# A change to a kernel

A Trainium2 kernel in raw Bass. Each change is traced through the code before it is run; then its result is given, and at the end why.

## The kernel

This version passes the check below. Parts that the changes do not touch are left out, as marked.

~~~python
from contextlib import ExitStack
import concourse.bass as bass
from concourse import mybir
F32 = mybir.dt.float32
BF16 = mybir.dt.bfloat16
I32 = mybir.dt.int32
ALU = mybir.AluOpType
ACT = mybir.ActivationFunctionType
AX = mybir.AxisListType
P = 128
B = 8
S = 256
# ... lines 13 to 24 left out
        self.eng, self.sem, self.n = eng, sem, 0
# ... lines 26 to 29 left out
class Env:
    def __init__(self, nc, dram, ctx):
# ... lines 32 to 37 left out
        self.ps = ctx.enter_context(nc.psum_tensor("ps", [P, 8, BANK], F32))
        self.arena = ctx.enter_context(nc.sbuf_tensor("arena", [P, ARENA], F32))
        self.top = 0
    def take(self, shape, dt):
# ... lines 42 to 47 left out
        assert self.top + words <= ARENA, (self.top, words)
        view = self.arena[0:shape[0], self.top:self.top + words]
        self.top += words
# ... lines 51 to 57 left out
    def release(self, top):
        self.top = top
# ... lines 60 to 63 left out
        for name, rows, cols in pieces:
# ... lines 65 to 71 left out
class Stage:
# ... lines 73 to 76 left out
    def sb(self, name, shape, dt=F32):
        self.ctx.callback(self.env.release, self.env.top)
        return self.env.take(shape, dt)
    def sem(self, name):
        self.sems.append(self.nc.alloc_semaphore(f"{self.name}_{name}"))
        return self.sems[-1]
# ... lines 83 to 89 left out
    x_tok, x_feat, ident, ps = env.x_tok, env.x_feat, env.ident, env.ps
    with ExitStack() as ctx:
        st = Stage(env, ctx, "load")
# ... lines 93 to 112 left out
    x_tok, x_feat, branch, ident, ps = env.x_tok, env.x_feat, env.branch, env.ident, env.ps
    with ExitStack() as ctx:
        st = Stage(env, ctx, name)
# ... lines 116 to 166 left out
HM = 32
# ... lines 168 to 192 left out
    ps, x_feat = env.ps, env.x_feat
    W = m["W"]
    with ExitStack() as ctx:
        st = Stage(env, ctx, "mem_in")
# ... lines 197 to 301 left out
def memory_chunk(env, m, c):
    ps = env.ps
# ... lines 304 to 308 left out
    bank = lambda n, rows=HM, w=CH: ps[0:rows, n, :].rearrange("p (b t) -> p b t", t=w)
    with ExitStack() as ctx:
        st = Stage(env, ctx, f"chunk{c}")
# ... lines 312 to 388 left out
        def _(dve):
# ... lines 390 to 434 left out
            if not last:
# ... lines 436 to 443 left out
                for n in range(2):
                    got = ps[0:HM, 2 + n, :].rearrange("p (b r d) -> p b r d", r=2, d=HM)
                    tt(m["Wst"][:, n, :, :], upd[:, 0, n, :, :], got[:, :, 0, :], ALU.add)
                    ins = tt(m["Sst"][:, n, :, :], upd[:, 1, n, :, :], got[:, :, 1, :], ALU.add)
# ... lines 448 to 450 left out
    ps = env.ps
    W = m["W"]
    with ExitStack() as ctx:
        st = Stage(env, ctx, "mem_out")
# ... lines 455 to 494 left out
        st = Stage(env, ctx, "mem")
# ... lines 496 to 515 left out
WEIGHTS[1] = [("winT", P, D), ("b_in", P, D), ("g_res", P, 1), ("g_init", P, D), ("response", P, 2 * S),
              ("token_no", P, S), ("patch_no", P, 2), ("before", P, P), ("ones", P, P)]
def layout1(i, np):
# ... lines 519 to 524 left out
    return {"winT": np.asarray(i["L0_xattn_W_in"]).T, "b_in": rep(i["L0_xattn_b_in"]),
# ... lines 526 to 528 left out
            "before": (n[:, None] < n[None, :]).astype(np.float32), "ones": np.ones((P, P), np.float32)}
# ... lines 530 to 536 left out
def stage1(env):
    ps, x_feat, x_tok, branch = env.ps, env.x_feat, env.x_tok, env.branch
    with ExitStack() as ctx:
        st = Stage(env, ctx, "depool")
# ... lines 541 to 558 left out
        names = ("w_loaded", "lens_loaded", "ctx_loaded", "totals_ready", "offsets_ready", "hits_ready", "hits_used",
                 "ms_ready", "ms_scaled", "rms_ready", "u_ready", "s_ready", "s_copied", "wg_ready", "pick_ready",
# ... lines 561 to 570 left out
        def _(act):
# ... lines 572 to 583 left out
            act.activation(depooled[:, :, :], ps[:, 4:8, :].rearrange("p n (t d) -> p (n t) d", d=D), ACT.Copy
                           ).then_inc(s["s_copied"], 1)
# ... lines 586 to 644 left out
        def _(pe):
            pe.wait_ge(s["w_loaded"], 16)
            pe.wait_ge(s["totals_ready"], 1)
            pe.matmul(ps[:, 0, 0:B], W("before"), lens[:, 0:B], start=True, stop=True).then_inc(s["offsets_ready"], 1)
# ... lines 649 to 666 left out
            pe.wait_ge(s["s_copied"], 1)
# ... lines 668 to 706 left out
    nc, ps, x_feat, ident = env.nc, env.ps, env.x_feat, env.ident
    W = e["W"]
    with ExitStack() as ctx:
        st = Stage(env, ctx, "rank")
# ... lines 711 to 875 left out
    ps, x_feat, ident, branch = env.ps, env.x_feat, env.ident, env.branch
    W = e["W"]
    with ExitStack() as ctx:
        st = Stage(env, ctx, "mlp0")
# ... lines 880 to 945 left out
        st = Stage(env, ctx, "exp0")
# ... lines 947 to 970 left out
def stage3(env):
    ps, x_feat, ident, branch = env.ps, env.x_feat, env.ident, env.branch
    with ExitStack() as ctx:
        st = Stage(env, ctx, "linatt")
# ... lines 975 to 1037 left out
        def _(dve):
# ... lines 1039 to 1064 left out
            got = ps[:, :, :].rearrange("p b (w c) -> p (b w) c", w=2)
            link(ts(inv[:, 0, :, :], got[:, :, D:KVW], 1e-4, None, ALU.add))
            link(dve.reciprocal(inv[:, 1, :, :], inv[:, 0, :, :]))
            tt(con[:, :, :].rearrange("p t (h e) -> p t h e", e=HD1),
               got[:, :, 0:D].rearrange("p t (h e) -> p t h e", e=HD1),
# ... lines 1070 to 1079 left out
WEIGHTS[5] = [("wr", P, E1), ("br", P, E1), ("gate", P, EX * F1), ("up", P, EX * F1), ("down", FH, EX * 2 * D),
              ("spread", E1, E1 * FH), ("before", P, P), ("ones", P, P), ("restart", P, NT * E1)]
def layout5(i, np):
# ... lines 1083 to 1089 left out
    return {"wr": a("router_w"), "br": np.broadcast_to(a("router_b"), (P, E1)), "gate": cols("w_gate", "sw_gate"),
            "up": cols("w_up", "sw_up"), "down": down.reshape(FH, EX * 2 * D),
            "spread": np.repeat(np.eye(E1, dtype=f), FH, 1), "before": (n[:, None] < n[None, :]).astype(f),
            "ones": np.ones((P, P), f), "restart": restart.reshape(P, NT * E1)}
LAYOUT[5] = layout5
def route_top2(env, W, wt, wT):
    ps, x_feat, ident = env.ps, env.x_feat, env.ident
    with ExitStack() as ctx:
        st = Stage(env, ctx, "route")
        buf = lambda n: st.sb(n, [P, NT, E1])
        prob, rest, eq, seen, m1, both, weight = (buf(n) for n in
                                                  ("prob", "rest", "eq", "seen", "m1", "both", "weight"))
# ... lines 1102 to 1112 left out
        def _(pe):
# ... lines 1114 to 1118 left out
            pe.matmul(ps[:, 1, 0:E1 * NT], W("before"), by_e[:, :], start=True, stop=False)
# ... lines 1120 to 1171 left out
    ps, x_feat, ident, branch = env.ps, env.x_feat, env.ident, env.branch
# ... lines 1173 to 1179 left out
        st = Stage(env, ctx, "mlp1")
# ... lines 1181 to 1259 left out
class LongAttention:
    def __init__(self, st, nk, tiles, vd, q_of, k_of, v_of, out_of, unroll, head_col=None, stack=None, values=None):
        self.rows = stack or P
        self.values = values
        self.unroll = unroll
        self.env, self.nc, self.ps = st.env, st.nc, st.env.ps
# ... lines 1266 to 1313 left out
        for i, (c, rows) in enumerate(self.groups[g]):
# ... lines 1315 to 1323 left out
        for i, (c, rows) in enumerate(self.groups[g]):
# ... lines 1325 to 1335 left out
    def pe_rest(self, pe, u, k, ahead, before=True):
        ahead(0)
        self.pe_turn(pe, u, k, 0)
        if before:
# ... lines 1340 to 1342 left out
        if before:
# ... lines 1344 to 1365 left out
        for i, (c, rows) in enumerate(self.groups[g]):
# ... lines 1367 to 1370 left out
        for a, b, rows in spans:
# ... lines 1372 to 1463 left out
    def run_dve(self, dve, heads, new_head=None):
        self.start_dve(dve)
        def body(i, first):
            for j in range(self.unroll):
                h = i * self.unroll + j
                for qt in range(2):
                    u, k = 2 * h + qt, 2 * j + qt
                    before = not (first and k == 0)
# ... lines 1472 to 1479 left out
                    if before:
# ... lines 1481 to 1505 left out
        for t0, t1, rows in spans_of(self.n_full, self.rest, self.slots[0].shape[1]):
# ... lines 1507 to 1516 left out
def split_to_dram(env, name, chunks, rows, cols, stores, source=None, load=None):
    with ExitStack() as ctx:
        st = Stage(env, ctx, name)
# ... lines 1520 to 1575 left out
class KeyMajorAttention:
    def __init__(self, st, heads, hd, rows, lanes, tiles, nk, out_of):
        self.env, self.nc, self.ps = st.env, st.nc, st.env.ps
        self.heads, self.hd, self.rows, self.lanes, self.tiles, self.nk, self.out_of = (heads, hd, rows, lanes, tiles,
                                                                                       nk, out_of)
# ... lines 1581 to 1601 left out
        names = ("ones_ready", "v_loaded", "v_ready", "stacks_loaded", "s_ready", "s_free", "split_ready", "turned_max",
                 "rows_ready", "max_loaded", "st_ready", "exp_done", "pv_done", "o_copied", "back_turned", "out_done",
                 "bank_clear", "dve_own", "pool_own")
        self.sem = {n: st.sem(n) for n in names}
# ... lines 1606 to 1619 left out
        link = Chain(pool, s["pool_own"])
# ... lines 1621 to 1656 left out
    def pe_scores(self, pe, u):
# ... lines 1658 to 1660 left out
        c, rows = self.tiles[t]
# ... lines 1662 to 1671 left out
        ins.then_inc(s["st_ready"], 1)
# ... lines 1673 to 1676 left out
        rows = self.tiles[t][1]
# ... lines 1678 to 1740 left out
    def run_act(self, act):
# ... lines 1742 to 1745 left out
        for u in range(total):
            act.wait_ge(s["st_ready"], u + 1)
# ... lines 1748 to 1781 left out
    def dve_out(self, dve, link, g):
# ... lines 1783 to 1785 left out
        got = self.ps[:, 7, P:3 * P].rearrange("p (q h d) -> p q h d", q=2, h=4)
        link(dve.reciprocal(self.rsum[:, :, :], got[:, :, :, self.hd]))
        dve.tensor_tensor(self.out_of(b, h0).rearrange("p q (h d) -> p q h d", d=self.hd), got[:, :, :, 0:self.hd],
# ... lines 1789 to 1792 left out
        link = Chain(dve, s["dve_own"])
# ... lines 1794 to 1820 left out
def stage7(env):
# ... lines 1822 to 1826 left out
        st = Stage(env, ctx, "memory_mask")
# ... lines 1828 to 1852 left out
    with ExitStack() as inner:
# ... lines 1854 to 1862 left out
        def _(sp):
            def fetch(b):
# ... lines 1865 to 1867 left out
                if b >= 2:
                    sp.wait_ge(s["st_ready"], (b - 1) * att.per_batch * att.steps)
# ... lines 1870 to 1914 left out
        st = Stage(env, ctx, "wide_norm")
# ... lines 1916 to 1935 left out
                ins = dve.bn_aggr(moments[:, t, :], stats[:, t, :])
            link(ins)
            dve.tensor_scalar(rstd[:, :], moments[:, :, 1], 1e-6, None, ALU.add).then_inc(moments_ready, 1)
            dve.wait_ge(std_ready, 1)
            link(dve.reciprocal(rstd[:, :], std[:, :]))
            for t in range(NT):
                ins = dve.tensor_scalar(branch[:, t, :], branch[:, t, :], moments[:, t, 0:1], rstd[:, t:t + 1],
                                        ALU.subtract, ALU.mult)
            link(ins)
            dve.wait_ge(ln_loaded, 16)
            link(dve.tensor_tensor(branch[:, :, :], branch[:, :, :],
                                   ln[:, 0:1, :].to_broadcast([P, NT, D]), ALU.mult))
            dve.tensor_tensor(branch[:, :, :], branch[:, :, :], ln[:, 1:2, :].to_broadcast([P, NT, D]), ALU.add)
class WideSlots:
    LAG = 12
    UNITS = B * HP
    STEPS = 7
    SLOTS = UNITS * STEPS
    CHUNK_AT = {1: 0, 2: 1, 4: 2, 5: 3}
    def __init__(self):
        self.tiles = key_tiles([KN])
        cut = [0, 401, 801, 1201, SC]
        self.chunks = list(zip(cut[:-1], cut[1:]))
        self.first, self.end = -self.STEPS, self.SLOTS + self.LAG + 4
        self.index, self.act_count, self.dve_count = {}, {}, {}
        n = a = d = 0
        for s in range(self.first, self.end):
            for key in self.ring_of(s):
                self.index[key] = n
                n += 1
                if key[0] in ("q", "v", "bcast"):
                    a += 1
                    self.act_count[key] = a
                else:
                    d += 1
                    self.dve_count[key] = d
        self.order = sorted(self.index, key=self.index.get)
    def tiles_of(self, k):
        return range(2 * k, min(2 * k + 2, len(self.tiles)))
    def unit(self, s, lag=0):
        return (divmod(s - lag, self.STEPS) if 0 <= s - lag < self.SLOTS else None)
    def ring_of(self, s):
        u, k = divmod(s, self.STEPS)
        keys = []
        if u + 1 < self.UNITS and k == 0:
            keys.append(("q", u + 1))
        if 0 <= s < self.SLOTS and s % 14 < len(self.tiles):
            keys.append(("v", s // 14, s % 14))
        if u + 1 < self.UNITS and k in self.CHUNK_AT:
            keys.append(("k", u + 1, self.CHUNK_AT[k]))
        if k == 0 and 0 <= u - 1 < self.UNITS:
            keys.append(("turn", u - 1))
        if k == 1 and 0 <= u - 1 < self.UNITS:
            keys.append(("bcast", u - 1))
        last = s - self.LAG - 3 - 6
        if last >= 0 and last % (self.STEPS * HP) == self.STEPS * (HP - 1):
            keys.append(("out", last // (self.STEPS * HP)))
        return keys
def stage4(env):
    ps, branch, x_feat, ident = env.ps, env.branch, env.x_feat, env.ident
    with ExitStack() as ctx:
        st = Stage(env, ctx, "wide")
        plan = WideSlots()
        tiles, last_tile = plan.tiles, len(plan.tiles) - 1
        rest = tiles[-1][1]
        wt = st.sb("w", [P, slab_cols(WEIGHTS[4])])
        W = Pack(wt, WEIGHTS[4])
        ctxT = st.sb("ctxT", [P, 2, 2, SC])
        q = st.sb("q", [P, 2, S])
        kT = st.sb("kT", [P, 2, KN])
        sc = st.sb("sc", [P, 2, len(tiles), 2 * S])
        v = st.sb("v", [P, 2, len(tiles), 2 * P])
        top = st.sb("top", [P, 2, 2 * S])
        mx = st.sb("mx", [P, 4])
        mb = st.sb("mb", [P, 2, 2 * S])
        acc = st.sb("acc", [P, 2, 2 * S])
        inv = st.sb("inv", [P, S])
        oT = st.sb("oT", [P, HP, S])
        ones = st.sb("ones", [P, HW])
        w_loaded, ctx_loaded, null_moved = st.sem("w_loaded"), st.sem("ctx_loaded"), st.sem("null_moved")
# ... lines 2016 to 2021 stand in the diff
        def wait_copied(eng, key):
            if key in plan.act_count:
                eng.wait_ge(ring_act, plan.act_count[key])
            else:
                eng.wait_ge(ring_dve, plan.dve_count[key])
        @block.sync
        def _(sp):
            def fetch(b):
                if b >= 2:
                    sp.wait_ge(ring_ready, plan.index["v", 4 * (b - 2) + 3, last_tile] + 1)
                if b:
                    sp.wait_ge(ctx_loaded, 16 * b)
                sp.dma_start(ctxT[:, b % 2, :, :], env.dram["ctx_feat"][b].rearrange("(c p) s -> p c s", p=P)
                             ).then_inc(ctx_loaded, 16)
            sp.dma_start(wt[:, :], env.dram["w4"]).then_inc(w_loaded, 16)
            for n in range(2):
                sp.dma_start(v[rest - 1:rest, n, last_tile, :], env.dram["wide_null_v"]).then_inc(null_moved, 16)
            for b in range(B):
                fetch(b)
        @block.tensor
        def _(pe):
            def ring_bank(key):
                n = plan.index[key]
                if n >= 2:
                    wait_copied(pe, plan.order[n - 2])
                return n % 2
            def project(key):
                if key[0] == "q":
                    u = key[1]
                    bank = ring_bank(key)
                    return pe.matmul(ps[:, bank, 0:S], W("wq")[:, u % HP * P:u % HP * P + P],
                                     x_feat[:, u // HP * S:u // HP * S + S], start=True, stop=True)
                if key[0] == "k":
                    u, c = key[1:]
                    if u % HP == 0 and c == 0:
                        pe.wait_ge(ctx_loaded, 16 * (u // HP + 1))
                    bank = ring_bank(key)
                    lo, hi = plan.chunks[c]
                    for half in range(2):
                        ins = pe.matmul(ps[:, bank, 0:hi - lo],
                                        W("wk")[:, half * INNER + u % HP * P:half * INNER + u % HP * P + P],
                                        ctxT[:, u // HP % 2, half, lo:hi], start=(half == 0), stop=(half == 1))
                    return ins
                g, t = key[1:]
                bank = ring_bank(key)
                c0, rows = t * P, min(P, SC - t * P)
                for half in range(2):
                    ins = pe.matmul(ps[0:rows, bank, 0:2 * P], ctxT[:, g // 4 % 2, half, c0:c0 + rows],
                                    W("wv")[:, half * INNER + g % 4 * 2 * P:half * INNER + g % 4 * 2 * P + 2 * P],
                                    start=(half == 0), stop=(half == 1))
                return ins
            def scores(s, u, k):
                if k == 0:
                    wait_copied(pe, ("q", u))
# ... lines 2076 to 2081 stand in the diff
                        ins = pe.matmul(ps[0:rows, 2 + 2 * (s % 2) + e, t % 2 * S:(t % 2 + 1) * S],
                                        kT[e * HW:(e + 1) * HW, u % 2, c0:c0 + rows],
                                        q[e * HW:(e + 1) * HW, u % 2, :], start=True, stop=True)
                ins.then_inc(st_ready, 1)
            def values(s, u, k):
                if k == 0 and u >= 2:
                    pe.wait_ge(normed, u - 1)
                wait_copied(pe, ("v", u // 2, plan.tiles_of(k)[-1]))
                pe.wait_ge(exp_done, s + 1)
                for t in plan.tiles_of(k):
                    rows = tiles[t][1]
                    for e in range(2):
                        c0 = u % 2 * P + e * HW
                        ins = pe.matmul(ps[e * HW:(e + 1) * HW, 6 + u % 2, 0:S], v[0:rows, u // 2 % 2, t, c0:c0 + HW],
                                        sc[0:rows, u % 2, t, e * S:(e + 1) * S], start=(t == 0), stop=(t == last_tile))
                ins.then_inc(pv_done, 1)
            pe.wait_ge(w_loaded, 16)
            pe.wait_ge(null_moved, 32)
            pe.wait_ge(null_k_ready, 1)
            pe.wait_ge(ones_ready, 1)
            for s in range(plan.first, plan.end):
                if plan.unit(s):
                    scores(s, *plan.unit(s))
                if plan.unit(s, plan.LAG):
                    values(s - plan.LAG, *plan.unit(s, plan.LAG))
                for key in plan.ring_of(s):
                    if key[0] in ("q", "k", "v"):
                        project(key).then_inc(ring_ready, 1)
                    elif key[0] == "turn":
                        pe.wait_ge(folded, key[1] + 1)
                        bank = ring_bank(key)
                        for j in range(4):
                            ins = pe.transpose(ps[:, bank, j * P:(j + 1) * P], top[:, 0, j * P:(j + 1) * P], ident[:, :])
                        ins.then_inc(ring_ready, 1)
                    elif key[0] == "bcast":
                        wait_copied(pe, ("turn", key[1]))
                        bank = ring_bank(key)
                        for j in range(4):
                            ins = pe.matmul(ps[:, bank, j * P:(j + 1) * P], mx[:, j:j + 1].to_broadcast([P, P]),
                                            ident[:, :], start=True, stop=True)
                        ins.then_inc(ring_ready, 1)
                    else:
                        pe.wait_ge(normed, HP * (key[1] + 1))
                        bank = ring_bank(key)
                        for qt in range(2):
                            for p in range(HP):
                                ins = pe.matmul(ps[:, bank, qt * D:(qt + 1) * D], oT[:, p, qt * P:(qt + 1) * P],
                                                W("wout")[:, p * D:(p + 1) * D], start=(p == 0), stop=(p == HP - 1))
                        ins.then_inc(ring_ready, 1)
                done = plan.unit(s, plan.LAG + 1)
                if done and done[1] == plan.STEPS - 1:
                    u = done[0]
                    pe.wait_ge(added, (plan.STEPS - 1) * (u + 1))
                    for lane in range(2):
                        for e in range(2):
                            ins = pe.matmul(ps[e * HW:(e + 1) * HW, 6 + u % 2, S:2 * S], ones[:, :],
                                            acc[:, lane, e * S:(e + 1) * S], start=(lane == 0), stop=(lane == 1))
                    ins.then_inc(sums_done, 1)
        @block.scalar
        def _(act):
            act.wait_ge(null_moved, 32)
            for s in range(plan.first, plan.end):
                if plan.unit(s):
                    u, k = plan.unit(s)
                    n = len(plan.tiles_of(k))
                    rows = tiles[2 * k][1]
                    act.wait_ge(st_ready, s + 1)
                    if u >= 2:
                        act.wait_ge(pv_done, s - 2 * plan.STEPS + 1)
                        act.wait_ge(added, (plan.STEPS - 1) * (u - 2) + max(k, 1))
                    src = ps[0:rows, 2 + 2 * (s % 2):4 + 2 * (s % 2), 0:n * S].rearrange("p e (j q) -> p e j q", j=n)
                    dst = sc[0:rows, u % 2, 2 * k:2 * k + n, :].rearrange("p j (e q) -> p e j q", e=2)
                    act.activation(dst, src, ACT.Copy).then_inc(s_copied, 1)
                if plan.unit(s, plan.LAG - 1):
                    u, k = plan.unit(s, plan.LAG - 1)
                    n = len(plan.tiles_of(k))
                    rows = tiles[2 * k][1]
                    act.wait_ge(sub_done, s - plan.LAG + 2)
                    x = sc[0:rows, u % 2, 2 * k:2 * k + n, :]
                    act.activation(x, x, ACT.Exp).then_inc(exp_done, 1)
                for key in plan.ring_of(s):
                    if key not in plan.act_count:
                        continue
                    bank = plan.index[key] % 2
                    act.wait_ge(ring_ready, plan.index[key] + 1)
                    if key[0] == "q":
                        u = key[1]
                        if u >= 2:
                            act.wait_ge(st_ready, plan.STEPS * (u - 1))
                        act.activation(q[:, u % 2, :], ps[:, bank, 0:S], ACT.Copy, scale=HW ** -0.5).then_inc(ring_act, 1)
                    elif key[0] == "v":
                        g, t = key[1:]
                        rows = min(P, SC - t * P)
                        if g >= 2:
                            act.wait_ge(pv_done, plan.STEPS * (2 * g - 3) + t // 2 + 1)
                        act.activation(v[0:rows, g % 2, t, :], ps[0:rows, bank, 0:2 * P], ACT.Copy).then_inc(ring_act, 1)
                    else:
                        u = key[1]
                        if u >= 2:
                            act.wait_ge(sub_done, plan.STEPS * (u - 1))
                        act.activation(mb[:, u % 2, :], ps[:, bank, :], ACT.Copy).then_inc(ring_act, 1)
        @block.gpsimd
        def _(pool):
            pool.memset(ones[:, :], 1.0).then_inc(ones_ready, 1)
            for s in range(plan.SLOTS):
                u, k = plan.unit(s)
                if k == 0:
                    continue
                n = len(plan.tiles_of(k))
                rows = tiles[2 * k][1]
                pool.wait_ge(exp_done, s + 1)
                if k == 1 and u:
                    pool.wait_ge(sums_done, u)
                if k > 1:
                    pool.wait_ge(added, (plan.STEPS - 1) * u + k - 1)
                before = sc[0:rows, u % 2, 0:2, :] if k == 1 else acc[0:rows, 0:n, :]
                pool.tensor_tensor(acc[0:rows, 0:n, :], before, sc[0:rows, u % 2, 2 * k:2 * k + n, :], ALU.add
                                   ).then_inc(added, 1)
        @block.vector
        def _(dve):
            link = Chain(dve, dve_own)
            dve.wait_ge(w_loaded, 16)
            for n in range(2):
                ins = dve.tensor_copy(kT[:, n, SC:KN], W("null_k"))
            ins.then_inc(null_k_ready, 1)
            for s in range(plan.first, plan.end):
                if plan.unit(s, 1):
                    u, k = plan.unit(s, 1)
# ... lines 2210 to 2223 stand in the diff
                        continue
                    bank = plan.index[key] % 2
                    dve.wait_ge(ring_ready, plan.index[key] + 1)
                    if key[0] == "k":
                        u, c = key[1:]
                        lo, hi = plan.chunks[c]
                        if u >= 2:
                            dve.wait_ge(st_ready, plan.STEPS * (u - 1))
                        dve.tensor_copy(kT[:, u % 2, lo:hi], ps[:, bank, 0:hi - lo]).then_inc(ring_dve, 1)
                    elif key[0] == "turn":
                        u = key[1]
                        if u:
                            dve.wait_ge(ring_ready, plan.index["bcast", u - 1] + 1)
                        dve.tensor_reduce(mx[:, :], ps[:, bank, :].rearrange("p (j k) -> p j k", j=4), AX.X, ALU.max
                                          ).then_inc(ring_dve, 1)
                    else:
                        b = key[1]
                        dve.tensor_copy(branch[:, b * BT:(b + 1) * BT, :],
                                        ps[:, bank, 0:2 * D].rearrange("p (t d) -> p t d", d=D)).then_inc(ring_dve, 1)
                if plan.unit(s, plan.LAG - 2):
                    u, k = plan.unit(s, plan.LAG - 2)
                    n = len(plan.tiles_of(k))
                    rows = tiles[2 * k][1]
                    if k == 0:
                        wait_copied(dve, ("bcast", u))
                    x = sc[0:rows, u % 2, 2 * k:2 * k + n, :]
                    dve.tensor_tensor(x, x, mb[0:rows, u % 2, None, :].to_broadcast([rows, n, 2 * S]), ALU.subtract
                                      ).then_inc(sub_done, 1)
                done = plan.unit(s, plan.LAG + 2)
                if done and done[1] == plan.STEPS - 1:
                    u = done[0]
                    dve.wait_ge(sums_done, u + 1)
                    link(dve.reciprocal(inv[:, :], ps[:, 6 + u % 2, S:2 * S]))
                    if u >= HP:
                        dve.wait_ge(ring_ready, plan.index["out", u // HP - 1] + 1)
                    dve.tensor_tensor(oT[:, u % HP, :], ps[:, 6 + u % 2, 0:S], inv[:, :], ALU.mult).then_inc(normed, 1)
    wide_norm(env)
STAGE_FUNCS[4] = stage4
SL = 64
DQ = D // 4
DHS = D // 2
SB = B * SL
WEIGHTS[8] = [("w1", P, 2 * DHS), ("b1", DHS, 1), ("w2", DHS, SL), ("b2", P, SL), ("tau", P, 1), ("slotT", P, SL),
              ("wih", P, 3 * D), ("whh", P, 3 * D), ("bih", P, 3), ("bhh", P, 3), ("wq", P, DQ), ("bq", DQ, 1),
              ("wk", P, DQ), ("bk", DQ, 1), ("wv", P, D), ("bv", SL, D), ("ln_g", SL, D), ("ln_b", SL, D),
              ("wvp", P, D), ("bvp", P, 1), ("wo", P, D), ("bo", P, D), ("ones", P, 1)]
def layout8(i, np):
    a = lambda n: np.asarray(i["L2_ffn_" + n])
    rep = lambda v, n=P: np.broadcast_to(v, (n, v.shape[-1]))
    return {"w1": a("w1").reshape(2, D, DHS).transpose(1, 0, 2).reshape(D, 2 * DHS), "b1": a("b1")[:, None],
            "w2": a("w2"), "b2": rep(a("b2")), "tau": rep(a("tau")), "slotT": a("slot_init").T, "wih": a("Wih").T,
            "whh": a("Whh").T, "bih": a("bih").reshape(3, D).T, "bhh": a("bhh").reshape(3, D).T, "wq": a("wq"),
            "bq": a("bq")[:, None], "wk": a("wk"), "bk": a("bk")[:, None], "wv": a("wv"), "bv": rep(a("bv"), SL),
            "ln_g": rep(a("ln_g"), SL), "ln_b": rep(a("ln_b"), SL), "wvp": a("wvp"), "bvp": a("bvp")[:, None],
            "wo": a("wo"), "bo": rep(a("bo")), "ones": np.ones((P, 1), np.float32)}
LAYOUT[8] = layout8
def stage8(env):
    ps, x_feat, x_tok, ident, branch = env.ps, env.x_feat, env.x_tok, env.ident, env.branch
    with ExitStack() as ctx:
        st = Stage(env, ctx, "slots")
        wt = st.sb("w", [P, slab_cols(WEIGHTS[8])])
        W = Pack(wt, WEIGHTS[8])
        mean = st.sb("mean", [P, 2])
        bias1 = st.sb("bias1", [DHS, 1])
        hT = st.sb("hT", [DHS, T])
        tau = st.sb("tau", [P, 3])
        logit, left, alpha = (st.sb(n, [P, NT, SL]) for n in ("logit", "left", "alpha"))
        top = st.sb("top", [P, NT, 8])
        sums = st.sb("sums", [P, 2, NT])
        alphaT = st.sb("alphaT", [SL, T])
        den = st.sb("den", [SL, 2, B])
        si = st.sb("si", [SL, B, D])
        siT = st.sb("siT", [P, SB])
        gh = st.sb("gh", [P, 3, SL])
        gate = st.sb("gate", [P, 4, SB])
        new = st.sb("new", [P, SB])
        qT, kT = st.sb("qT", [DQ, SB]), st.sb("kT", [DQ, SB])
        v = st.sb("v", [SL, B, D])
        att, attT = st.sb("att", [SL, B, SL]), st.sb("attT", [SL, B, SL])
        am = st.sb("am", [SL, 3, B])
# ... lines 2304 to 2431 left out
        def _(dve):
# ... lines 2433 to 2444 left out
            got = ps[:, 6, 0:3 * SL].rearrange("p (c k) -> p c k", c=3)
            link(tt(gh[:, :, :], got, W("bhh")[:, :, None].to_broadcast([P, 3, SL]), ALU.add))
# ... lines 2447 to 2451 left out
            for t in range(NT):
                ins = dve.max(top[:, t, :], logit[:, t, :])
            link(ins)
            tt(alpha[:, :, :], logit[:, :, :], over(top[:, :, 0]), ALU.subtract).then_inc(s["shifted"], 1)
            for t in range(NT):
                ins = dve.match_replace(left[:, t, :], top[:, t, :], logit[:, t, :], -3e38)
# ... lines 2458 to 2501 left out
            got = ps[0:SL, 4:6, :].rearrange("p n (b d) -> p (n b) d", d=D)
            for b in range(B):
                ins = dve.bn_stats(stats[:, b, :], got[:, b, :])
# ... lines 2505 to 2511 left out
            for b in range(B):
                ins = ts(y[:, b, :], got[:, b, :], moments[:, b, 0:1], std[:, 0, b:b + 1], ALU.subtract, ALU.mult)
# ... lines 2514 to 2531 left out
def project_qkv(env, name, W, w_tile, w_dram, q, k, v, bias=None, scale=1.0):
    ps, x_feat = env.ps, env.x_feat
    with ExitStack() as ctx:
        st = Stage(env, ctx, name)
# ... lines 2536 to 2562 left out
        def _(dve):
# ... lines 2564 to 2569 left out
            got = ps[:, 0:4, :].rearrange("p n (t d) -> p (n t) d", d=D)
            if bias:
                dve.tensor_tensor(v, got, W("bv")[:, None, :].to_broadcast([P, NT, D]), ALU.add)
            else:
                dve.tensor_copy(v, got)
def project_out(env, name, w_out, bias):
    ps, branch, ident = env.ps, env.branch, env.ident
    with ExitStack() as ctx:
        st = Stage(env, ctx, name)
# ... lines 2579 to 2599 left out
        def _(dve):
            dve.wait_ge(out_ready, 1)
            got = ps[:, 4:8, :].rearrange("p n (t d) -> p (n t) d", d=D)
            if bias is None:
                dve.tensor_copy(branch[:, :, :], got)
            else:
                dve.tensor_tensor(branch[:, :, :], got, bias[:, None, :].to_broadcast([P, NT, D]), ALU.add)
def stage10(env):
# ... lines 2608 to 2611 left out
    with ExitStack() as ctx:
        st = Stage(env, ctx, "crossself")
# ... lines 2614 to 2628 left out
        with ExitStack() as inner:
# ... lines 2630 to 2637 left out
            def _(sp):
                def fetch(b):
# ... lines 2640 to 2642 left out
                    if b >= 2:
                        sp.wait_ge(s["st_ready"], (b - 1) * att.per_batch * att.steps)
# ... lines 2645 to 2682 left out
class ShortAttention:
    def __init__(self, st, sets, q_of, k_of, v, head_mask, add_terms, finish):
        self.env, self.ps, self.sets = st.env, st.env.ps, sets
# ... lines 2686 to 2706 left out
    def run_pool(self, pool):
        pool.sem_inc(self.s_ready, 4)
        def step(u, k, before):
# ... lines 2710 to 2735 left out
        st, j = k % self.sets, k // self.sets
# ... lines 2737 to 2745 left out
    def run_pe(self, pe):
        def step(u, k, before):
            self.pe_scores(pe, u, k)
            if before >= 2:
                self.pe_turn(pe, u - 2, (k - 2) % self.unroll)
            if before >= 3:
# ... lines 2752 to 2759 left out
    def run_act(self, act):
        act.sem_inc(self.exp_done, 2)
        def step(u, k, before):
# ... lines 2763 to 2772 left out
    def run_dve(self, dve):
# ... lines 2774 to 2786 left out
        def step(u, k, before):
# ... lines 2788 to 2792 left out
            if before >= 2:
                copy(u - 2, (k - 2) % self.unroll)
            if before >= 3:
# ... lines 2796 to 2822 left out
    both = st.sb("ident_causal", [P, 4 * P])
# ... lines 2824 to 2839 left out
        st = Stage(env, ctx, "causal")
# ... lines 2841 to 2883 left out
def position_consts(i, np):
# ... lines 2885 to 2889 left out
    for _ in range(3):
        top = (rest.view(np.uint32) & np.uint32(0xFFFF0000)).view(np.float32)
        parts.append(top)
        rest = rest - top
# ... lines 2894 to 2898 left out
    ps, branch, x_feat = env.ps, env.branch, env.x_feat
    with ExitStack() as ctx:
        st = Stage(env, ctx, "diff")
# ... lines 2902 to 3030 left out
    rows = lambda w: w.reshape(FT, P, D).transpose(1, 0, 2).reshape(P, FI)
# ... lines 3032 to 3034 left out
    nc, ps, x_feat, x_tok, ident, branch = env.nc, env.ps, env.x_feat, env.x_tok, env.ident, env.branch
    with ExitStack() as ctx:
        st = Stage(env, ctx, "quant")
# ... lines 3038 to 3173 left out
~~~

## The check

Each version is built for the chip and then run in the instruction-level simulator with its race detector on. The run must end, and the outputs must be finite and agree with the reference within bounds. A version can fail by a data race, a semaphore race, a deadlock, NaN or inf, wrong values, a read of memory that it has not written, or a refusal by the build. The simulator fills memory that was never written with NaN and refuses most reads of bytes that still belong to an earlier tile.

## Change 1, to the kernel above

~~~diff
--- before.py
+++ after.py
@@ -2016,6 +2016,7 @@
         null_k_ready, ones_ready, dve_own = st.sem("null_k_ready"), st.sem("ones_ready"), st.sem("dve_own")
         ring_ready, ring_act, ring_dve = st.sem("ring_ready"), st.sem("ring_act"), st.sem("ring_dve")
         st_ready, s_copied, folded = st.sem("st_ready"), st.sem("s_copied"), st.sem("folded")
+        max_done = st.sem("max_done")
         sub_done, exp_done, added = st.sem("sub_done"), st.sem("exp_done"), st.sem("added")
         pv_done, sums_done, normed = st.sem("pv_done"), st.sem("sums_done"), st.sem("normed")
         block = st.block()
@@ -2076,6 +2077,7 @@
                     wait_copied(pe, ("k", u, 3))
                 if s >= 2:
                     pe.wait_ge(s_copied, s - 1)
+                    pe.wait_ge(max_done, s - 1)
                 for t in plan.tiles_of(k):
                     c0, rows = tiles[t]
                     for e in range(2):
@@ -2210,14 +2212,18 @@
                     n = len(plan.tiles_of(k))
                     rows = tiles[2 * k][1]
                     dve.wait_ge(s_copied, s)
-                    if k == 1 and u:
-                        wait = plan.index["turn", u - 1] + 1
-                        dve.wait_ge(ring_ready, wait)
-                    if k:
-                        before = sc[0:rows, u % 2, 0:2, :] if k == 1 else top[0:rows, 0:n, :]
-                        link(dve.tensor_tensor(top[0:rows, 0:n, :], before, sc[0:rows, u % 2, 2 * k:2 * k + n, :],
-                                               ALU.max))
+                    got = ps[0:rows, 2 + 2 * ((s - 1) % 2):4 + 2 * ((s - 1) % 2), 0:n * S].rearrange(
+                        "p e (j q) -> p e j q", j=n)
+                    most = top[0:rows, 0:n, :].rearrange("p j (e q) -> p e j q", e=2)
+                    if k == 0:
+                        if u:
+                            dve.wait_ge(ring_ready, plan.index["turn", u - 1] + 1)
+                        dve.tensor_copy(most, got).then_inc(max_done, 1)
+                    else:
+                        dve.wait_ge(max_done, s - 1)
+                        dve.tensor_tensor(most, got, most, ALU.max).then_inc(max_done, 1)
                     if k == plan.STEPS - 1:
+                        dve.wait_ge(max_done, s)
                         dve.tensor_tensor(top[:, 0, :], top[:, 0, :], top[:, 1, :], ALU.max).then_inc(folded, 1)
                 for key in plan.ring_of(s):
                     if key not in plan.dve_count:
~~~

### Trace

1. The hunks in order.
   - Hunk 1 allocates one semaphore, `max_done`.
   - Hunk 2 adds `pe.wait_ge(max_done, s - 1)` beside the `s_copied` wait in `scores`, guarding PSUM banks 2-5.
   - Hunk 3 moves the running maximum on the vector engine. It now reads the PSUM scores `got` instead of `sc`, fills `top` at k == 0 by `tensor_copy`, and replaces `link(...)` by counts on `max_done`. The wait for `turn` moves from k == 1 to k == 0, and the fold gets `wait_ge(max_done, s)`.
   - No tile is added and arena use does not change.

2. Count of `max_done`. The vector block at iteration s handles slot s-1. The k == 0 branch and the else branch each increment once, and the fold does not.
   - s = 1: slot 0, k = 0, the copy brings the count to 1.
   - s = 2: slot 1 waits for s-1 = 1, then makes 2.
   - s = 7: slot 6 waits for 6, makes 7, and the fold waits for `max_done` >= 7, which is that very instruction.
   - s = 8: slot 7, k = 0, makes 8.
   - Last, s = 224 if UNITS is 32: slot 223 makes 224 and the fold waits for 224.

   One in-order queue makes all the increments, and each is ordered behind the previous one. In-unit links go through the waits; the k == 0 copy follows the fold, which itself waited for the preceding count. No other increment can meet a wait, so the semaphore has one meaning per value.

3. Does the tensor engine overwrite a bank still being read? `scores` for s writes banks `2 + 2 * (s % 2) + e`, last used by slot s-2. Count s-1 means slots 0 to s-2 are reduced. At s = 2 the wait is 1, so slot 0 has left banks 2 and 3. At s = 100 the wait is 99, so slot 98 has left them. The pre-existing `s_copied` wait covers the scalar engine's read. Both readers are covered exactly.

4. Can the scalar and vector engines collide in one bank? The Trainium skill's PSUM page says that even two reads on one bank and quadrant raise a collision.
   - `dve.wait_ge(s_copied, s)` stays, for k == 0 too, so the scalar copy of slot s-1 has completed before the vector read of the same banks.
   - The scalar engine's next copy, slot s, uses the other pair.
   - Its copy of slot s+1 returns to this pair but needs `st_ready` >= s+2, hence `scores(s+1)`, which waits for `max_done` >= s, the vector read of slot s-1.

   That chain keeps the two readers apart. Ring traffic uses banks 0 and 1, and values use 6 and 7.

5. Shapes and legality. For n = 2, `got` is [rows, 2, 2, 256] with e stepping a bank and j stepping S. `most` is `top[0:rows, 0:2, :]` seen as [rows, e, j, q], e stepping S and j stepping 2*S.
   - Score writes use `t % 2 * S` inside bank `+ e`, so element (e, j, q) is tile 2k+j, lane e. The scalar engine's `dst` uses the same mapping into `sc`, so `top` keeps its old j, e, q layout.
   - The last step has n = 1 if the tile count is odd, and both views shrink alike.
   - Each operand has three free dimensions; stage 3 in the passing code already uses a three-free-dimension PSUM operand in `tt(con...)`. The Trainium skill's VectorE microcode material names `s3s3d3_tt`, three 3-D patterns, which agrees.
   - `tensor_tensor` has one PSUM input (`got`) and one SBUF input (`most`), within the limit of one PSUM tensor input. The output is SBUF and identical in pattern to `most`, so the in-place update is element for element.

6. Is every byte written before it is read? At slot 0, k = 0, `rows = tiles[0][1]`, a full tile of P, and n = 2, so the copy fills all of `top`. PSUM rows `0:rows` and columns `0:n*S` are those the matmuls wrote for `tiles_of(k)`. At k = 6 only the last tile's `rows` of the leading part are updated, and the fold reads the rest from earlier steps. Initialisation therefore now happens one step earlier and over the full tile.

7. Does the k == 0 copy overwrite `top` while something still reads it? For unit u it comes at iteration 7u+1. Earlier users are the fold of unit u-1 (iteration 7u) and the four transposes of key ("turn", u-1). The wait `ring_ready >= plan.index["turn", u - 1] + 1` covers the transposes, and those waited for `folded` >= u, so the fold is finished too. The old wait stood at k == 1 because nothing touched `top` at k == 0; it moved with the first write.

8. Can the earlier wait deadlock? For u = 1: ("turn", 0) is issued by the tensor engine at s = 7. There `scores(7)` needs `max_done` >= 6, made at vector iteration 6.
   - The transposes need `folded` >= 1, made at vector iteration 7 after `s_copied` >= 7, whose scores were issued at s = 6.
   - Still in iteration 7, the vector engine handles the ring key ("turn", 0) and waits for the same `ring_ready` count there. The new wait in iteration 8 is therefore already met and adds no edge.

9. Does the new tensor-engine wait close a cycle? `scores(s)` needs the first part of vector iteration s-1, hence all of iteration s-2.
   - Iteration s-2 needs ring keys issued by the tensor engine at s-2, earlier in its queue.
   - Its subtract for slot s-12 needs ("bcast", u) when that slot is 7u: s-2 = 7u+10, while the broadcast is issued at 7u+8 and copied by the scalar engine at that iteration.
   - That scalar iteration's exponential needs the subtract of vector iteration 7u+7, which is earlier.
   - The normalise part at s-2 concerns slot s-16, whose sums are issued at s-3.
   - Its `out` wait for u = HP(b+1) is at iteration 7*HP*(b+1)+20, against a ring issue at 7*HP*(b+1)+14.

   Every dependency traced here for `scores(s)` points to an iteration before s, so the new wait closes no cycle.

10. What went with the removed `link`? It ordered successive maxima and the fold; steps 2 and 7 supply both. The remaining link on `reciprocal` counts through the same Chain object, which counts only the calls made. Other vector writes keep their own semaphores: `kT` by `st_ready`, `mx` by the `bcast` wait. `inv` and `oT` sit between the same waits, and a `max_done` wait still follows each slot with k above 0.

11. Does dropping the read of `sc` loosen another hazard? The subtract on `sc` slot s-10 still follows `s_copied` >= s from the same iteration or an earlier one. The scalar overwrite two units later waits for `pv_done` and `added`, downstream of that subtract. Fewer readers leave nothing uncovered. Two left-out matters, the semaphore total and the Stage's cleanup, enter only through one extra `st.sem`, appended to `self.sems` like the rest.

12. Weighing: no fault was found. The riskiest new access is the vector read of score banks 2-5. It is closed on the tensor side by `pe.wait_ge(max_done, s - 1)` and on the scalar side by `dve.wait_ge(s_copied, s)`. The maximum is taken over the same raw scores that the scalar engine copies unscaled into fp32 `sc`, so the values should agree. The forecast is that the version passes.

Verdict before the run: it passes the check (chance of passing: 93 in 100).

### Result

The version passed the check. It also gave the right result on a Trainium2 chip.

## Why change 1 passed

A near version failed with a data race:

~~~text
PsumBankConflict: PSUM bank conflict (core 0): Activation READ(ps) and the earlier DVE READ(ps) both use PSUM bank 2, partitions 0-31, and nothing orders them: the earlier instruction is DVE instruction #904 and engine Activation is only synchronized with DVE instructions through #903.
Prior Instruction I-17557 : DVE TensorCopy wait:S[wide_st_ready]>=1 out=[dt.float32@arena_set+36234:[[41984, 128], [256, 2], [512, 2], [1, 256]]] in=[dt.float32@ps_set+1024:[[4096, 128], [1, 1024]]]  update:S[wide_max_done]++1
[cut]
~~~

From that version to this one:

~~~diff
--- before.py
+++ after.py
@@ -2212,5 +2212,5 @@
                     n = len(plan.tiles_of(k))
                     rows = tiles[2 * k][1]
-                    dve.wait_ge(st_ready, s)
+                    dve.wait_ge(s_copied, s)
                     got = ps[0:rows, 2 + 2 * ((s - 1) % 2):4 + 2 * ((s - 1) % 2), 0:n * S].rearrange(
                         "p e (j q) -> p e j q", j=n)
~~~

The change gives PSUM banks 2 to 5 a second reader: besides the scalar engine's `act.activation(dst, src, ACT.Copy)`, the vector engine now reads the same scores through `got`. The easiest place to break is between those two reads. The rule, from the simulator's message and the PSUM page alike, is that two engines may not use one bank and quadrant unordered, even when both only read.

Here `dve.wait_ge(s_copied, s)` holds the vector read of slot s-1 until the scalar copy of that slot is complete. In the other direction, the scalar copy two slots later waits on `st_ready`, whose matmuls wait for `max_done`, so the vector read is finished by then.

The near version had `dve.wait_ge(st_ready, s)` at that place. Its message shows the vector `TensorCopy` waiting only for `S[wide_st_ready]>=1`, reading `ps_set+1024`, which is bank 2, while the scalar engine reads bank 2 with nothing ordering them. Both engines were released by the same matmuls, so both could read at once. The scores were valid for each reader; only the order between the readers was missing.

The trace in hindsight. The forecast was right. Step 4 decided it: it named the read-against-read collision and closed it with the `s_copied` wait in one direction and the `st_ready` and `max_done` chain in the other, and the near run fails once that wait is replaced. Step 2 supposed 32 units, since the value of HP is not printed. The pass settles the deadlock doubt of steps 8 and 9 for the simulator, and the chip run gave the right result.

To carry over. When a second engine starts to read a PSUM bank that another engine also reads, check that a wait orders the two reads in both directions; waiting only for the matmul that wrote the bank leaves them free to collide.
